# Producing the layer 1 hidden state and the layer 3 update already transposed, with their PE transposes and the `h_one` buffer removed

A Trainium2 kernel in raw Bass, reviewed for correctness before it was run.

## The reference

~~~python
import numpy as np
import jax
import jax.numpy as jnp
def _softmax(x, axis=-1):
    return jax.nn.softmax(x, axis=axis)
def _gelu(x):
    return jax.nn.gelu(x, approximate=True)
def _silu(x):
    return jax.nn.silu(x)
def _sigmoid(x):
    return jax.nn.sigmoid(x)
def _layernorm(x, axis=-1, eps=1e-05):
    m = jnp.mean(x, axis=axis, keepdims=True)
    v = jnp.var(x, axis=axis, keepdims=True)
    return (x - m) / jnp.sqrt(v + eps)
def _scatter_add(tgt, idx, src, axis=0):
    return tgt.at[idx].add(src)
def _segment_sum(src, seg, n):
    return jax.ops.segment_sum(src, seg, n)
kernel_name = 'mk_gnn_resnorm_d4_gnn_r32_6e6a53'
def setup_inputs(seed: int=0):
    np.random.seed(seed)
    _w = jnp.asarray
    def _rec_inputs():
        import jax
        import jax.numpy as jnp
        _gk = jax.random.key(seed)
        x = -0.0009044 + 1 * jax.random.normal(jax.random.fold_in(_gk, 1), (3125, 16), jnp.float32)
        _s = jax.random.randint(jax.random.fold_in(_gk, 2), (50000,), 0, 3125, jnp.int32)
        _d = jax.random.randint(jax.random.fold_in(_gk, 3), (50000,), 0, 3125, jnp.int32)
        _loop = jnp.arange(3125, dtype=jnp.int32)
        src = jnp.concatenate([_s, _d, _loop])
        dst = jnp.concatenate([_d, _s, _loop])
        _o = jnp.argsort(dst, stable=True)
        src = src[_o]
        dst = dst[_o]
        edge_attr_16 = 0.000189758 + 1.00013 * jax.random.normal(jax.random.fold_in(_gk, 13), (103125, 16), jnp.float32)
        edge_attr_8 = -5.3897e-05 + 0.999841 * jax.random.normal(jax.random.fold_in(_gk, 14), (103125, 8), jnp.float32)
        edge_type_230 = jax.random.randint(jax.random.fold_in(_gk, 16), (103125,), 0, 230, jnp.int32)
        edge_type_8 = jax.random.randint(jax.random.fold_in(_gk, 17), (103125,), 0, 8, jnp.int32)
        node_vec1 = -0.00472126 + 0.997171 * jax.random.normal(jax.random.fold_in(_gk, 18), (3125, 1), jnp.float32)
        return (x, src, dst, edge_attr_16, edge_attr_8, edge_type_230, edge_type_8, node_vec1)
    x, src, dst, edge_attr_16, edge_attr_8, edge_type_230, edge_type_8, node_vec1 = _rec_inputs()
    def _L0_gnn_setup():
        import jax, jax.numpy as jnp
        import numpy as np
        N_NODES = 3125
        N_EDGES = 100000
        D_FEAT = 16
        key = jax.random.key(seed)
        k1, k2, k3 = jax.random.split(key, 3)
        x = jax.random.normal(k1, (N_NODES, D_FEAT), dtype=jnp.float32)
        edge_index = jax.random.randint(k2, (2, N_EDGES), 0, N_NODES, dtype=jnp.int64)
        edge_attr = jax.random.normal(k3, (N_EDGES, D_FEAT), dtype=jnp.float32)
        return {'x': x, 'edge_index': edge_index, 'edge_attr': edge_attr}
    _L0_gnn_all = _L0_gnn_setup()
    _L0_gnn_in = {k: v for k, v in _L0_gnn_all.items() if k in ()}
    del _L0_gnn_all
    def _L1_gnn_setup():
        import jax, jax.numpy as jnp
        import numpy as np
        N_NODES = 3125
        N_EDGES = 100000
        NUM_REL = 8
        def _rgcn_layer(x, src, dst, edge_type, W, root, bias):
            out = x @ root + bias
            x_src = x[src]
            for r in range(W.shape[0]):
                mask = (edge_type == r).astype(x.dtype)
                s = jax.ops.segment_sum(x_src * mask[:, None], dst, num_segments=x.shape[0])
                cnt = jax.ops.segment_sum(mask, dst, num_segments=x.shape[0])
                agg = s / jnp.clip(cnt, 1.0)[:, None]
                out = out + agg @ W[r]
            return out
        key = jax.random.key(seed)
        ks = jax.random.split(key, 9)
        x = jax.random.normal(ks[0], (N_NODES, 16), dtype=jnp.float32)
        edge_index = jax.random.randint(ks[1], (2, N_EDGES), 0, N_NODES, dtype=jnp.int32)
        edge_type = jax.random.randint(ks[2], (N_EDGES,), 0, NUM_REL, dtype=jnp.int32)
        s1 = 1.0 / np.sqrt(16.0)
        s2 = 1.0 / np.sqrt(32.0)
        W1 = jax.random.normal(ks[3], (NUM_REL, 16, 32), dtype=jnp.float32) * s1
        root1 = jax.random.normal(ks[4], (16, 32), dtype=jnp.float32) * s1
        b1 = jnp.zeros((32,), dtype=jnp.float32)
        W2 = jax.random.normal(ks[5], (NUM_REL, 32, 16), dtype=jnp.float32) * s2
        root2 = jax.random.normal(ks[6], (32, 16), dtype=jnp.float32) * s2
        b2 = jnp.zeros((16,), dtype=jnp.float32)
        return {'x': x, 'edge_index': edge_index, 'edge_type': edge_type, 'W1': W1, 'root1': root1, 'b1': b1, 'W2': W2, 'root2': root2, 'b2': b2}
    _L1_gnn_all = _L1_gnn_setup()
    _L1_gnn_in = {k: v for k, v in _L1_gnn_all.items() if k in ('W1', 'root1', 'b1', 'W2', 'root2', 'b2')}
    del _L1_gnn_all
    def _L2_gnn_setup():
        import jax, jax.numpy as jnp
        import numpy as np
        C = 0.01
        EPS = 1e-06
        MIN_NORM = 1e-10
        BALL_EPS = 1e-05
        def _norm(x):
            return jnp.sqrt(jnp.clip(jnp.sum(x * x, axis=-1, keepdims=True), MIN_NORM))
        def log_map_zero(x, c):
            sc = jnp.sqrt(c)
            n = _norm(x)
            return jnp.arctanh(jnp.clip(sc * n, -1.0 + BALL_EPS, 1.0 - BALL_EPS)) * x / (sc * n)
        def exp_map_zero(v, c):
            sc = jnp.sqrt(c)
            n = _norm(v)
            return jnp.tanh(sc * n) * v / (sc * n)
        def project_to_ball(x, c):
            n = _norm(x)
            maxn = (1.0 - BALL_EPS) / jnp.sqrt(c)
            return jnp.where(n > maxn, x * (maxn / n), x)
        def mobius_add(x, y, c):
            x2 = jnp.sum(x * x, axis=-1, keepdims=True)
            y2 = jnp.sum(y * y, axis=-1, keepdims=True)
            xy = jnp.sum(x * y, axis=-1, keepdims=True)
            num = (1.0 + 2.0 * c * xy + c * y2) * x + (1.0 - c * x2) * y
            den = 1.0 + 2.0 * c * xy + c * c * x2 * y2
            return num / jnp.clip(den, MIN_NORM)
        N, E, R, D = (50000, 12500, 230, 16)
        key = jax.random.key(seed)
        ks = jax.random.split(key, 8)
        h_hyper = project_to_ball(0.1 * jax.random.normal(ks[0], (N, D), dtype=jnp.float32), C)
        node_norm = jax.random.uniform(ks[1], (N, 1), dtype=jnp.float32)
        xav = float(np.sqrt(2.0 / (D + D)))
        rel_weight = xav * jax.random.normal(ks[2], (R, D, D), dtype=jnp.float32)
        loop_weight = xav * jax.random.normal(ks[3], (D, D), dtype=jnp.float32)
        rel_emb = 0.1 * jax.random.normal(ks[4], (R, D), dtype=jnp.float32)
        src = jax.random.randint(ks[5], (E,), 0, N, dtype=jnp.int32)
        dst = jax.random.randint(ks[6], (E,), 0, N, dtype=jnp.int32)
        etype = jax.random.randint(ks[7], (E,), 0, R, dtype=jnp.int32)
        return {'h_hyper': h_hyper, 'node_norm': node_norm, 'rel_weight': rel_weight, 'loop_weight': loop_weight, 'rel_emb': rel_emb, 'src': src, 'dst': dst, 'etype': etype}
    _L2_gnn_all = _L2_gnn_setup()
    _L2_gnn_in = {k: v for k, v in _L2_gnn_all.items() if k in ('rel_weight', 'loop_weight', 'rel_emb')}
    del _L2_gnn_all
    def _L3_gnn_setup():
        import jax, jax.numpy as jnp
        import numpy as np
        N_NODES = 3125
        N_EDGES = 100000
        D_NODE = 16
        D_EDGE = 8
        D_HIDDEN = 16
        key = jax.random.key(seed)
        ks = jax.random.split(key, 8)
        node_features = jax.random.normal(ks[0], (N_NODES, D_NODE), dtype=jnp.float32)
        edge_attr_e3nn = jax.random.normal(ks[1], (N_EDGES, D_EDGE), dtype=jnp.float32)
        node_attr_scalar_raw = jax.random.normal(ks[2], (N_NODES, 1), dtype=jnp.float32)
        W_msg_tp = jax.random.normal(ks[3], (D_NODE, D_EDGE, D_HIDDEN), dtype=jnp.float32)
        W_msg_lin = jax.random.normal(ks[4], (D_HIDDEN, D_HIDDEN), dtype=jnp.float32)
        W_upd_tp = jax.random.normal(ks[5], (D_NODE, D_HIDDEN, D_HIDDEN), dtype=jnp.float32)
        W_upd_lin = jax.random.normal(ks[6], (D_HIDDEN, D_NODE), dtype=jnp.float32)
        edge_index = jax.random.randint(ks[7], (2, N_EDGES), 0, N_NODES, dtype=jnp.int64)
        return {'node_features': node_features, 'edge_attr_e3nn': edge_attr_e3nn, 'node_attr_scalar_raw': node_attr_scalar_raw, 'W_msg_tp': W_msg_tp, 'W_msg_lin': W_msg_lin, 'W_upd_tp': W_upd_tp, 'W_upd_lin': W_upd_lin, 'edge_index': edge_index}
    _L3_gnn_all = _L3_gnn_setup()
    _L3_gnn_in = {k: v for k, v in _L3_gnn_all.items() if k in ('W_msg_tp', 'W_msg_lin', 'W_upd_tp', 'W_upd_lin')}
    del _L3_gnn_all
    return {'x': x, 'src': src, 'dst': dst, 'edge_attr_16': edge_attr_16, 'edge_attr_8': edge_attr_8, 'edge_type_230': edge_type_230, 'edge_type_8': edge_type_8, 'node_vec1': node_vec1, 'L1_gnn_W1': _L1_gnn_in['W1'], 'L1_gnn_root1': _L1_gnn_in['root1'], 'L1_gnn_b1': _L1_gnn_in['b1'], 'L1_gnn_W2': _L1_gnn_in['W2'], 'L1_gnn_root2': _L1_gnn_in['root2'], 'L1_gnn_b2': _L1_gnn_in['b2'], 'L2_gnn_rel_weight': _L2_gnn_in['rel_weight'], 'L2_gnn_loop_weight': _L2_gnn_in['loop_weight'], 'L2_gnn_rel_emb': _L2_gnn_in['rel_emb'], 'L3_gnn_W_msg_tp': _L3_gnn_in['W_msg_tp'], 'L3_gnn_W_msg_lin': _L3_gnn_in['W_msg_lin'], 'L3_gnn_W_upd_tp': _L3_gnn_in['W_upd_tp'], 'L3_gnn_W_upd_lin': _L3_gnn_in['W_upd_lin']}
def reference(x, src, dst, edge_attr_16, edge_attr_8, edge_type_230, edge_type_8, node_vec1, L1_gnn_W1, L1_gnn_root1, L1_gnn_b1, L1_gnn_W2, L1_gnn_root2, L1_gnn_b2, L2_gnn_rel_weight, L2_gnn_loop_weight, L2_gnn_rel_emb, L3_gnn_W_msg_tp, L3_gnn_W_msg_lin, L3_gnn_W_upd_tp, L3_gnn_W_upd_lin):
    import jax
    import jax.numpy as jnp
    def _L0_gnn_ref(x, edge_index, edge_attr):
        import jax, jax.numpy as jnp
        import numpy as np
        N_NODES = 3125
        N_EDGES = 100000
        D_FEAT = 16
        nb_node = x.shape[0]
        dst = edge_index[1]
        sums = jax.ops.segment_sum(edge_attr, dst, num_segments=nb_node)
        counts = jax.ops.segment_sum(jnp.ones((edge_attr.shape[0],), dtype=edge_attr.dtype), dst, num_segments=nb_node)
        denom = jnp.where(counts > 0, counts, jnp.ones_like(counts))
        return sums / denom[:, None]
    def _L1_gnn_ref(x, edge_index, edge_type, W1, root1, b1, W2, root2, b2):
        import jax, jax.numpy as jnp
        import numpy as np
        N_NODES = 3125
        N_EDGES = 100000
        NUM_REL = 8
        def _rgcn_layer(x, src, dst, edge_type, W, root, bias):
            out = x @ root + bias
            x_src = x[src]
            for r in range(W.shape[0]):
                mask = (edge_type == r).astype(x.dtype)
                s = jax.ops.segment_sum(x_src * mask[:, None], dst, num_segments=x.shape[0])
                cnt = jax.ops.segment_sum(mask, dst, num_segments=x.shape[0])
                agg = s / jnp.clip(cnt, 1.0)[:, None]
                out = out + agg @ W[r]
            return out
        src, dst = (edge_index[0], edge_index[1])
        h = _rgcn_layer(x, src, dst, edge_type, W1, root1, b1)
        h = jax.nn.relu(h)
        h = _rgcn_layer(h, src, dst, edge_type, W2, root2, b2)
        return h
    def _L2_gnn_ref(h_hyper, node_norm, rel_weight, loop_weight, rel_emb, src, dst, etype):
        import jax, jax.numpy as jnp
        import numpy as np
        C = 0.01
        EPS = 1e-06
        MIN_NORM = 1e-10
        BALL_EPS = 1e-05
        def _norm(x):
            return jnp.sqrt(jnp.clip(jnp.sum(x * x, axis=-1, keepdims=True), MIN_NORM))
        def log_map_zero(x, c):
            sc = jnp.sqrt(c)
            n = _norm(x)
            return jnp.arctanh(jnp.clip(sc * n, -1.0 + BALL_EPS, 1.0 - BALL_EPS)) * x / (sc * n)
        def exp_map_zero(v, c):
            sc = jnp.sqrt(c)
            n = _norm(v)
            return jnp.tanh(sc * n) * v / (sc * n)
        def project_to_ball(x, c):
            n = _norm(x)
            maxn = (1.0 - BALL_EPS) / jnp.sqrt(c)
            return jnp.where(n > maxn, x * (maxn / n), x)
        def mobius_add(x, y, c):
            x2 = jnp.sum(x * x, axis=-1, keepdims=True)
            y2 = jnp.sum(y * y, axis=-1, keepdims=True)
            xy = jnp.sum(x * y, axis=-1, keepdims=True)
            num = (1.0 + 2.0 * c * xy + c * y2) * x + (1.0 - c * x2) * y
            den = 1.0 + 2.0 * c * xy + c * c * x2 * y2
            return num / jnp.clip(den, MIN_NORM)
        c = C
        N = h_hyper.shape[0]
        h_tan = log_map_zero(h_hyper, c)
        msg_tan = jnp.einsum('ei,eio->eo', h_tan[src], rel_weight[etype])
        msg_tan = msg_tan + rel_emb[etype]
        msg = exp_map_zero(msg_tan, c)
        en = node_norm[dst, 0]
        norm_sum = jax.ops.segment_sum(en, dst, num_segments=N)
        w = en / (norm_sum[dst] + EPS)
        lam = 2.0 / (1.0 - c * jnp.sum(msg * msg, axis=-1) + EPS)
        wl = w * lam
        numer = jax.ops.segment_sum(wl[:, None] * msg, dst, num_segments=N)
        denom = jax.ops.segment_sum(wl, dst, num_segments=N) + EPS
        h_agg = project_to_ball(numer / denom[:, None], c)
        loop_hyp = exp_map_zero(h_tan @ loop_weight, c)
        h_new = mobius_add(h_agg, loop_hyp, c)
        return h_new
    def _L3_gnn_ref(node_features, edge_attr_e3nn, node_attr_scalar_raw, W_msg_tp, W_msg_lin, W_upd_tp, W_upd_lin, edge_index):
        import jax, jax.numpy as jnp
        import numpy as np
        N_NODES = 3125
        N_EDGES = 100000
        D_NODE = 16
        D_EDGE = 8
        D_HIDDEN = 16
        n_nodes = node_features.shape[0]
        row = edge_index[0]
        col = edge_index[1]
        norm_msg_tp = 1.0 / np.float32(np.sqrt(D_NODE * D_EDGE))
        norm_upd_tp = 1.0 / np.float32(np.sqrt(D_NODE * D_HIDDEN))
        norm_lin = 1.0 / np.float32(np.sqrt(D_HIDDEN))
        x_j = node_features[col]
        m = jnp.einsum('ei,ej,ijh->eh', x_j, edge_attr_e3nn, W_msg_tp) * norm_msg_tp
        m = jax.nn.silu(m)
        m = m @ W_msg_lin * norm_lin
        agg = jax.ops.segment_sum(m, row, num_segments=n_nodes)
        u = jnp.einsum('ni,nh,ihk->nk', node_features, agg, W_upd_tp) * norm_upd_tp
        u = jax.nn.silu(u)
        u = u @ W_upd_lin * norm_lin
        return node_features + u
    edge_index = jnp.stack([src, dst])
    deg = jnp.maximum(jax.ops.segment_sum(jnp.ones(dst.shape, jnp.float32), dst, num_segments=3125), 1.0)
    deg_isqrt = deg ** (-0.5)
    x = _layernorm(x + _L0_gnn_ref(x, edge_index, edge_attr_16), axis=-1)
    x = _layernorm(x + _L1_gnn_ref(x, edge_index, edge_type_8, L1_gnn_W1, L1_gnn_root1, L1_gnn_b1, L1_gnn_W2, L1_gnn_root2, L1_gnn_b2), axis=-1)
    x = _layernorm(x + _L2_gnn_ref(x, deg_isqrt[:, None], L2_gnn_rel_weight, L2_gnn_loop_weight, L2_gnn_rel_emb, src, dst, edge_type_230), axis=-1)
    x = _layernorm(x + _L3_gnn_ref(x, edge_attr_8, node_vec1, L3_gnn_W_msg_tp, L3_gnn_W_msg_lin, L3_gnn_W_upd_tp, L3_gnn_W_upd_lin, edge_index), axis=-1)
    return x
_drawn_inputs = setup_inputs
def setup_inputs(seed=0):
    import zlib
    import numpy as np
    out = dict(_drawn_inputs(seed))
    spreads = {'L1_gnn_b1': (0.0, 0.1), 'L1_gnn_b2': (0.0, 0.1)}
    factors = {'L2_gnn_rel_emb': 3.4}
    for name, (base, spread) in spreads.items():
        noise = np.random.default_rng([zlib.crc32(name.encode()), seed]).standard_normal(out[name].shape)
        drawn = base * np.exp(spread * noise) if base else spread * noise
        out[name] = jnp.asarray(drawn.astype(out[name].dtype))
    for name, factor in factors.items():
        out[name] = (out[name] * factor).astype(out[name].dtype)
    return out
~~~

## The kernel before

This version passed the check below.

Parts that the change does not touch are left out, as marked.

~~~python
from contextlib import ExitStack
import concourse.bass as bass
from concourse import mybir
F32 = mybir.dt.float32
BF16 = mybir.dt.bfloat16
I32 = mybir.dt.int32
ALU = mybir.AluOpType
ACT = mybir.ActivationFunctionType
AX_X = mybir.AxisListType.X
RMAX = bass.bass_isa.ReduceOp.max
P = 128
N_NODES = 3125
N_EDGES = 103125
NW = -(-N_NODES // P)
T = -(-N_EDGES // P)
G = 13
NG = T // G
assert T % G == 0 and NG % 2 == 0
ON_CHIP = {"l1a": 4}
FEED = 3
MAX_ON = max(ON_CHIP.values())
RUN = 3
RUNS = -(-G // RUN)
D = 16
# ... lines 25 to 28 left out
BANK = 512
WIDE = NW * R1 * D
BN = P // R1
NB = P * NW // BN
BW = P // BN
F = D + 1
BANK_B = BANK // F - 1
BANKS_B = -(-NB // BANK_B)
SUMS_B = BANKS_B * BANK_B
# ... lines 38 to 44 left out
NB_HALF = NB // 2
SHIFT0 = P - BN0
SHIFT = P - BN
MOVE = SUMS_B * F
TAB = R2 * D
CH = (TAB + D) // 8
LAST_TAB = TAB - 7 * CH
K1 = D + 1
KX = 3 * K1
KS = 2 * KX
C = 0.01
EPS = 1e-6
MIN_NORM = 1e-10
BALL_EPS = 1e-5
LN_EPS = 1e-5
MAXN = (1.0 - BALL_EPS) / 0.1
SMALL_ATANH = 0.2
SUB = [(0, 7), (7, G)]
def build(nc, x, dst, src, src_flat, tile_first, attr16, attr8, rel230, rel8, w1, root1, b1, w2, root2, b2,
          relw, loopw, relemb, wmsg, wmlin, wupd, wulin, out):
    x_table = nc.dram_tensor("x_table", [P * NW, D], F32, kind="Internal").ap()
    y_table = nc.dram_tensor("y_table", [P * NW * R1, D], F32, kind="Internal").ap()
    t_table = nc.dram_tensor("t_table", [P * NW * R2, D], F32, kind="Internal").ap()
    z_table = nc.dram_tensor("z_table", [P * NW, D], F32, kind="Internal").ap()
    inv_table = nc.dram_tensor("inv_table", [P * NW, R1], F32, kind="Internal").ap()
    lane_rows = nc.dram_tensor("lane_rows", [P, T], BF16, kind="Internal").ap()
    ctx = ExitStack()
    with ctx:
        def sb(name, shape, dt=F32):
            return ctx.enter_context(nc.sbuf_tensor(name, shape, dt))
        def sem(name):
            return ctx.enter_context(nc.semaphore(name))
# ... lines 77 to 91 left out
        first_off = sb("first_off", [P, NG, RUNS], I32)
        big = sb("big", [P, T * D])
        weights_big = sb("weights_big", [P, TAB + D])
        moving = sb("moving", [P, 2, MOVE])
        hot_lane = sb("hot_lane", [P, 2, G, P])
        rows = sb("rows", [P, 2, G, D])
# ... lines 98 to 112 left out
        tick = sb("tick", [P, 1])
        part_i = sb("part_i", [P, 3], I32)
        part_f = sb("part_f", [P, 3 + R1])
        w1_sb = sb("w1_sb", [P, H1])
        root1_sb = sb("root1_sb", [D + 1, H1])
        w2_sb = sb("w2_sb", [H1 + 1, R1 * D + D])
        wmsg_sb = sb("wmsg_sb", [P, D])
        wmlin_sb = sb("wmlin_sb", [D, D])
        wupd_sb = sb("wupd_sb", [P, 2, D])
        wulin_sb = sb("wulin_sb", [D, D])
        stat = sb("stat", [KS, 2, P], BF16)
        tan_part = sb("tan_part", [P, 3, NW, D + 1], BF16)
        xin = sb("xin", [P, NW, D])
        xc = sb("xc", [P, NW, D])
        na = sb("na", [P, NW, D])
        nb = sb("nb", [P, NW, D])
        ncx = sb("ncx", [P, NW, D])
        x_one = sb("x_one", [P, NW, D + 1])
        h_one = sb("h_one", [P, NW, H1 + 1])
        base2 = sb("base2", [P, NW, D])
        loopv = sb("loopv", [P, NW, D])
        inv_key = sb("inv_key", [P, NB])
        deg = sb("deg", [P, NW])
        w_node = sb("w_node", [P, NW])
        nodeT = sb("nodeT", [H1 + 1, NW, P])
        s_ = {n: sb("n_" + n, [P, NW]) for n in ("a", "b", "c", "d", "e", "f", "g", "h")}
        acc = ctx.enter_context(nc.psum_tensor("acc", [P, 7 * BANK], F32))
        misc = ctx.enter_context(nc.psum_tensor("misc", [P, BANK], F32))
        acc_bank = acc[:, :].rearrange("p (b c) -> p b c", c=BANK)
        node_sums = misc[:, 0:NW * F].rearrange("p (w f) -> p w f", f=F)
        sums_0 = moving[0:BN0, 0, 0:NB0 * F0].rearrange("p (b f) -> p b f", f=F0)
        counts_ps = acc[:, BANKS_B0 * BANK:BANKS_B0 * BANK + NW * R1]
        sums_b = moving[:, 0, 0:SUMS_B * F].rearrange("p (b f) -> p b f", f=F)
        acc_src = acc[:, 0:NW * D]
        zt_ps = acc[:, BANK:5 * BANK]
        m_ps = [acc[:, 5 * BANK:5 * BANK + G * D], acc[:, 6 * BANK:6 * BANK + G * D]]
        attr16_sb = big[:, :].rearrange("p (t d) -> p t d", d=D)
        stage = [big[:, 0:TAB], big[:, TAB:2 * TAB]]
        w_rows = weights_big[0:K1, :]
        w_part = [big[0:K1, i * (TAB + D) // 2:(i + 1) * (TAB + D) // 2].bitcast(BF16) for i in range(3)]
        w_high_mid = weights_big[0:KS, 0:(TAB + D) // 2].bitcast(BF16)
        w_low = weights_big[0:KX, (TAB + D) // 2:TAB + D].bitcast(BF16)
        tan_stack = moving[:, 0, 0:NW * KS].rearrange("p (w q) -> p w q", w=NW)
        tan_stack_T = moving[0:KS, 1, 0:NW * P // 2].bitcast(BF16).rearrange("p (w e) -> p w e", w=NW)
        attr8_sb = big[:, 0:T * A8].rearrange("p (t d) -> p t d", d=A8)
        outer_e = [big[:, T * A8 + s * G * P:T * A8 + (s + 1) * G * P] for s in range(2)]
        outer_T = [weights_big[:, s * G * P:(s + 1) * G * P].rearrange("p (k e) -> p k e", e=P) for s in range(2)]
        own = 2 * G * P + T * A8
        hot_T = [big[:, own + s * MAX_ON * P // 2:own + (s + 1) * MAX_ON * P // 2].bitcast(BF16) for s in range(2)]
        own += MAX_ON * P
        lane_row = [big[:, own + s * MAX_ON * P // 2:own + (s + 1) * MAX_ON * P // 2].bitcast(BF16) for s in range(2)]
        own += MAX_ON * P
        all_windows = [big[:, own + s * NW * D:own + (s + 1) * NW * D] for s in range(2)]
        own += 2 * NW * D
        x_part = [big[:, own + i * NW * D // 2:own + (i + 1) * NW * D // 2].bitcast(BF16) for i in range(3)]
        own += 3 * NW * D // 2
        assert own <= T * D
        hot_flat = hot_lane[:, :, :, :].rearrange("p s k e -> p (s k e)")
        flat_i = hot_flat[:, 0:T].bitcast(I32)
        flat_b = hot_flat[:, T:T + T // 2].bitcast(BF16)
        int_a = moving[:, 0, 0:T].bitcast(I32)
        int_b = moving[:, 0, T:2 * T].bitcast(I32)
        int_c = moving[:, 0, 2 * T:3 * T].bitcast(I32)
        int_d = moving[:, 0, 3 * T:4 * T].bitcast(I32)
        int_e = moving[:, 1, 0:T].bitcast(I32)
        int_t = moving[:, 1, T:2 * T].bitcast(I32)
        flt_w = moving[:, 1, 2 * T:3 * T]
        flt_t = moving[:, 1, 3 * T:4 * T]
        flt_u = moving[:, 1, T:2 * T]
        s_edges = sem("edges_loaded")
        s_attr16 = sem("attr16_loaded")
# ... lines 184 to 204 left out
        PH = ("l0", "l1a", "l1b", "l2", "l3")
# ... lines 206 to 263 left out
        COLUMNS = {"l1a": D, "l1b": D, "l2": F}
# ... lines 265 to 277 left out
        def _(sp):
# ... lines 279 to 281 left out
            sp.dma_start(xin[:, :, :].rearrange("p w d -> p (w d)"), x).then_inc(s_edges, 16)
            sp.dma_start(big[:, :], attr16).then_inc(s_attr16, 16)
            sp.dma_start(flat_i, src_flat).then_inc(s_flat, 16)
            sp.wait_ge(s_consts, 1)
# ... lines 286 to 319 left out
            sp.wait_ge(s_table, 2)
            sp.dma_start(y_table.rearrange("(p w) d -> p (w d)", p=P), moving[:, 0, 0:WIDE]).then_inc(s_written, 16)
            t_rows = t_table.rearrange("(p w r) d -> p w (r d)", p=P, w=NW)
            def store(w, s, i):
# ... lines 324 to 328 left out
            sp.wait_ge(s_tabst[1], 16 * (NW // 2))
            sp.dma_start(big[:, 0:T * A8], attr8).then_inc(s_attr8, 16)
            sp.wait_ge(s_table, 3)
            sp.dma_start(z_table.rearrange("(p w) d -> p (w d)", p=P),
# ... lines 333 to 337 left out
        def _(pool):
# ... lines 339 to 341 left out
            nc.gpsimd.iota(part[:, :], [[0, 1]], base=0, channel_multiplier=1,
                           allow_small_or_imprecise_dtypes=True).then_inc(s_iota, 1)
            pool.wait_ge(s_violation, 1)
            nc.gpsimd.partition_all_reduce(flag[:, 1:2], flag[:, 0:1], P, RMAX).then_inc(s_allviol, 1)
# ... lines 346 to 383 left out
        def _(act):
            served = [0]
            def function(out_, in_, func, scale=1.0):
                served[0] += 1
                act.wait_ge(s_toact, served[0])
                nc.scalar.activation(out_, in_, func, scale=scale).then_inc(s_fromact, 1)
            function(s_["g"][:, :], s_["f"][:, :], ACT.Sqrt)
            function(s_["d"][:, :], s_["c"][:, :], ACT.Sqrt)
            function(s_["d"][:, :], s_["c"][:, :], ACT.Sqrt)
            function(s_["c"][:, :], s_["b"][:, :], ACT.Sqrt, scale=C)
            function(s_["g"][:, :], s_["f"][:, :], ACT.Ln)
            def evacuate(w, s, i):
                if later(w):
                    act.wait_ge(s_tabst[s], 16 * i)
                for c in (0, 2, 4, 6):
                    act.wait_ge(s_tabps, 8 * w + c + 1)
                    nc.scalar.copy(stage[s][:, c * CH:(c + 1) * CH], acc[:, c * BANK:c * BANK + CH]).then_inc(s_ev_a, 1)
            windows(act, evacuate)
            function(s_["c"][:, :], s_["b"][:, :], ACT.Sqrt, scale=C)
            function(s_["d"][:, :], s_["c"][:, :], ACT.Tanh)
            def hyperbolic(g, s, i):
                act.wait_ge(s_norm, g + 1)
# ... lines 406 to 408 left out
            pairs(act, hyperbolic)
            function(s_["c"][:, :], s_["b"][:, :], ACT.Sqrt)
            function(s_["d"][:, :], s_["c"][:, :], ACT.Sqrt)
            def last_layer(g, s, i):
                if later(g):
                    act.wait_ge(s_mps, g - 1)
                act.wait_ge(s_trans, g + 1)
                for c in range(0, G, 4):
                    n = min(4, G - c)
                    last = nc.scalar.copy(outer_T[s][:, c:c + n, :].rearrange("p k e -> p (k e)"),
                                          zt_ps[:, c * P:(c + n) * P])
                last.then_inc(s_outT, 1)
                act.wait_ge(s_mps, g + 1)
                if later(g):
                    act.wait_ge(s_ready["l3"], 2 * (g - 1))
                nc.scalar.activation(msg[:, s, :, 0:D], m_ps[s].rearrange("p (k d) -> p k d", d=D), ACT.Silu,
                                     scale=float((D * A8) ** -0.5)).then_inc(s_silu, 1)
            pairs(act, last_layer)
            function(nb[:, :, :], misc[:, 0:NW * D].rearrange("p (w d) -> p w d", d=D), ACT.Silu,
                     scale=float((D * D) ** -0.5))
            function(s_["d"][:, :], s_["c"][:, :], ACT.Sqrt)
        @block.vector
        def _(dve):
            V = nc.vector
            steps = [0]
            asked = [0]
            def link(ins):
                steps[0] += 1
                ins.then_inc(s_dve, 1)
                dve.wait_ge(s_dve, steps[0])
            def to_act(ins):
                asked[0] += 1
                ins.then_inc(s_toact, 1)
                dve.wait_ge(s_fromact, asked[0])
            def bc(ap, n):
                return ap[:, :, None].to_broadcast([P, ap.shape[1], n])
            def layer_norm(v):
                link(V.reduce_sum(s_["a"][:, :], v, AX_X))
                link(V.tensor_scalar(s_["a"][:, :], s_["a"][:, :], 1.0 / D, None, ALU.mult))
                link(V.tensor_tensor(na[:, :, :], v, bc(s_["a"], D), ALU.subtract))
                link(V.tensor_tensor(ncx[:, :, :], na[:, :, :], na[:, :, :], ALU.mult))
                link(V.reduce_sum(s_["b"][:, :], ncx[:, :, :], AX_X))
                to_act(V.tensor_scalar(s_["c"][:, :], s_["b"][:, :], 1.0 / D, LN_EPS, ALU.mult, ALU.add))
                link(V.reciprocal(s_["e"][:, :], s_["d"][:, :]))
                link(V.tensor_tensor(xc[:, :, :], na[:, :, :], bc(s_["e"], D), ALU.mult))
            link(V.memset(zeros[:, :], 0.0))
            link(V.memset(w2_sb[:, :], 0.0))
            link(V.memset(x_one[:, :, :], 1.0))
            link(V.memset(h_one[:, :, :], 1.0))
            V.memset(weights_big[:, TAB:], 0.0).then_inc(s_consts, 1)
            dve.wait_ge(s_iota, 1)
            V.tensor_scalar(ident[:, :], lane[:, :], part[:, 0:1], None, ALU.is_equal).then_inc(s_topose, 1)
            dve.wait_ge(s_edges, 6 * 16)
            def bits(to, ids, op, n):
                link(V.tensor_scalar(int_t, ids, n, None, op))
                link(V.tensor_copy(to, int_t))
            SHR = ALU.arith_shift_right
            bits(dst_key[:, :], int_a, ALU.bitwise_and, BN - 1)
            bits(dst_blk[:, :], int_a, SHR, BN.bit_length() - 1)
            bits(flt_w, int_e, SHR, BN.bit_length() - 1)
            bits(dst_key0[:, :], int_a, ALU.bitwise_and, BN0 - 1)
            bits(dst_blk0[:, :], int_a, SHR, BN0.bit_length() - 1)
            bits(src_row[:, :], int_a, ALU.bitwise_and, P - 1)
            bits(flt_t, int_a, SHR, P.bit_length() - 1)
            link(V.scalar_tensor_tensor(dst_row[:, :], src_row[:, :], float(NW), flt_t, ALU.mult, ALU.add))
            bits(src_lane[:, :], int_b, ALU.bitwise_and, P - 1)
            bits(src_win[:, :], int_b, SHR, P.bit_length() - 1)
# ... lines 476 to 521 left out
            NORM_STEPS = 11
            def norms(s, g, base):
# ... lines 524 to 530 left out
                step(V.reduce_sum(col["ss"][:, :], sq_e[:, :, :], AX_X))
                V.tensor_scalar(col["ssc"][:, :], col["ss"][:, :], MIN_NORM, None, ALU.max).then_inc(s_norm, 1)
                dve.wait_ge(s_tanh, 2 * g + 2)
                step(V.reciprocal(col["rz"][:, :], col["z"][:, :]))
# ... lines 535 to 703 left out
            def split_features():
# ... lines 705 to 710 left out
                ins.then_inc(s_xpart, 1)
            def to_tensor(ins):
                posed[0] += 1
                ins.then_inc(s_topose, 1)
# ... lines 715 to 729 left out
            firsts_0 = sums_0.rearrange("p (k b) f -> p k b f", k=BANKS_B0)[:, 1:, 0, :]
            to_tensor(V.tensor_tensor(firsts_0, firsts_0,
                                      acc_bank[0:BN0, 0:BANKS_B0 - 1, BANK_B0 * F0:(BANK_B0 + 1) * F0], ALU.add))
            counts = counts_ps.rearrange("p (w r) -> p w r", r=R1)
            link(V.reduce_sum(deg[:, :], counts, AX_X))
            to_act(V.tensor_scalar(s_["f"][:, :], deg[:, :], 1.0, None, ALU.max))
            link(V.reciprocal(s_["h"][:, :], s_["f"][:, :]))
            link(V.tensor_tensor(na[:, :, :], misc[:, 0:NW * D].rearrange("p (w d) -> p w d", d=D), bc(s_["h"], D), ALU.mult))
            link(V.tensor_tensor(nb[:, :, :], na[:, :, :], xin[:, :, :], ALU.add))
            link(V.reciprocal(s_["g"][:, :], s_["g"][:, :]))
            link(V.tensor_tensor(s_["f"][:, :], s_["g"][:, :], deg[:, :], ALU.mult))
            link(V.tensor_scalar(s_["f"][:, :], s_["f"][:, :], EPS, None, ALU.add))
            link(V.reciprocal(s_["f"][:, :], s_["f"][:, :]))
            link(V.tensor_tensor(w_node[:, :], s_["g"][:, :], s_["f"][:, :], ALU.mult))
            layer_norm(nb[:, :, :])
            V.tensor_copy(x_one[:, :, 0:D], xc[:, :, :]).then_inc(s_table, 1)
            split_features()
            link(V.tensor_scalar(inv_rel[:, :, :], counts, 1.0, None, ALU.max))
            V.reciprocal(inv_rel[:, :, :], inv_rel[:, :, :]).then_inc(s_inv, 1)
            dve.wait_ge(s_inv, 1)
            V.memset(tick[:, :], 0.0).then_inc(s_sumread, 1)
            dve.wait_ge(s_weights, 14 * 16)
            for i in range(3):
                V.tensor_copy(w_part[i], w_rows).then_inc(s_wsplit, 1)
                if i < 2:
                    dve.wait_ge(s_wsplit, i + 1)
                    link(V.tensor_tensor(w_rows, w_rows, w_part[i], ALU.subtract))
            messages("l1a")
            V.scalar_tensor_tensor(gather_row[:, :], src_row[:, :], float(R1), rel_f[:, :], ALU.mult, ALU.add
                                   ).then_inc(s_index, 1)
            to_tensor(sums_out(2))
            means = moving[:, 0, 0:WIDE].rearrange("p (w r d) -> p w r d", r=R1, d=D)
            for r in range(R1):
                last = V.tensor_tensor(means[:, :, r, :], rel_ps(r).rearrange("p (w d) -> p w d", d=D),
                                       inv_rel[:, :, r][:, :, None].to_broadcast([P, NW, D]), ALU.mult)
            to_tensor(last)
            to_tensor(V.tensor_copy(moving[:, 1, 0:WIDE], acc[:, 0:NW * P]))
            to_tensor(V.tensor_copy(nodeT[0:D + 1, :, :].rearrange("p w e -> p (w e)"), acc[0:D + 1, 0:NW * P]))
            h_ps = acc[:, 0:NW * H1].rearrange("p (w f) -> p w f", f=H1)
            to_tensor(V.tensor_scalar(h_one[:, :, 0:H1], h_ps, 0.0, None, ALU.max))
            to_tensor(V.tensor_copy(nodeT[0:H1 + 1, :, :].rearrange("p w e -> p (w e)"), acc[0:H1 + 1, 0:NW * P]))
            V.tensor_copy(flat(base2[:, :, :]), misc[:, 0:NW * D])
            V.tensor_copy(moving[:, 0, 0:WIDE], acc[:, 0:WIDE]).then_inc(s_table, 1)
            dve.wait_ge(s_table, 2)
            to_tensor(V.memset(tick[:, :], 0.0))
            link(V.tensor_copy(inv_key[:, :], misc[:, 0:NB]))
            dve.wait_ge(s_written, 32)
            messages("l1b")
            V.scalar_tensor_tensor(gather_row[:, :], src_row[:, :], float(R2), rel230_f[:, :], ALU.mult, ALU.add
                                   ).then_inc(s_index, 1)
            link(sums_out(3))
            to_tensor(V.tensor_tensor(means_b, sums_b[:, 0:NB, 0:D], inv_key[:, :, None].to_broadcast([P, NB, D]), ALU.mult))
            link(V.tensor_tensor(flat(nb[:, :, :]), misc[:, 0:NW * D], flat(base2[:, :, :]), ALU.add))
            link(V.tensor_tensor(nb[:, :, :], nb[:, :, :], xc[:, :, :], ALU.add))
            layer_norm(nb[:, :, :])
            link(V.tensor_tensor(na[:, :, :], xc[:, :, :], xc[:, :, :], ALU.mult))
            link(V.reduce_sum(s_["a"][:, :], na[:, :, :], AX_X))
            to_act(V.tensor_scalar(s_["b"][:, :], s_["a"][:, :], MIN_NORM, None, ALU.max))
            link(V.tensor_scalar(s_["d"][:, :], s_["c"][:, :], 1.0 - BALL_EPS, -1.0 + BALL_EPS, ALU.min, ALU.max))
            link(V.tensor_scalar(s_["e"][:, :], s_["d"][:, :], 1.0, None, ALU.add))
            link(V.tensor_scalar(s_["a"][:, :], s_["d"][:, :], -1.0, 1.0, ALU.mult, ALU.add))
# ... lines 791 to 808 left out
            for q in range(6):
                last = V.tensor_copy(tan_stack[:, :, q * K1:(q + 1) * K1], tan_part[:, q % 3, :, :])
            to_tensor(last)
            V.tensor_copy(tan_stack_T.rearrange("p w e -> p (w e)"), acc[0:KS, 0:NW * P]).then_inc(s_tangent, 1)
            def evacuate(w, s, i):
                if later(w):
                    dve.wait_ge(s_tabst[s], 16 * i)
                for c in (1, 3, 5):
                    dve.wait_ge(s_tabps, 8 * w + c + 1)
                    V.tensor_copy(stage[s][:, c * CH:(c + 1) * CH], acc[:, c * BANK:c * BANK + CH]).then_inc(s_ev_v, 1)
                dve.wait_ge(s_tabps, 8 * w + 8)
                V.tensor_copy(loopv[:, bass.ds(w, 1), :].rearrange("p o d -> p (o d)"), misc[:, LAST_TAB:CH])
                V.tensor_copy(stage[s][:, 7 * CH:TAB], misc[:, 0:LAST_TAB]).then_inc(s_ev_v, 1)
            windows(dve, evacuate)
            dve.wait_ge(s_ev_v, 4 * NW)
            link(V.tensor_tensor(na[:, :, :], loopv[:, :, :], loopv[:, :, :], ALU.mult))
            link(V.reduce_sum(s_["a"][:, :], na[:, :, :], AX_X))
            to_act(V.tensor_scalar(s_["b"][:, :], s_["a"][:, :], MIN_NORM, None, ALU.max))
            to_act(V.memset(tick[:, :], 0.0))
            link(V.reciprocal(s_["c"][:, :], s_["c"][:, :]))
# ... lines 829 to 859 left out
            link(V.tensor_tensor(na[:, :, :], loopv[:, :, :], bc(s_["a"], D), ALU.mult))
            link(V.tensor_tensor(nb[:, :, :], nb[:, :, :], na[:, :, :], ALU.add))
            link(V.tensor_tensor(nb[:, :, :], nb[:, :, :], bc(s_["f"], D), ALU.mult))
            link(V.tensor_tensor(nb[:, :, :], nb[:, :, :], xc[:, :, :], ALU.add))
            layer_norm(nb[:, :, :])
            V.memset(tick[:, :], 0.0).then_inc(s_table, 1)
            dve.wait_ge(s_table, 3)
# ... lines 867 to 877 left out
            def by_src(g, s):
# ... lines 879 to 886 left out
                for q, (k0, k1) in enumerate(SUB):
                    if not_first(g):
                        dve.wait_ge(s_used["l3"], 2 * g - 1 + q)
                    n = k1 - k0
                    V.tensor_tensor(moving[:, q, 0:n * NW * D].rearrange("p (k w d) -> p k w d", w=NW, d=D),
                                    hot_src[:, k0:k1, :][:, :, :, None].to_broadcast([P, n, NW, D]),
                                    msg[:, s, k0:k1, 0:D][:, :, None, :].to_broadcast([P, n, NW, D]), ALU.mult
# ... lines 894 to 896 left out
                if later(g):
                    by_src(g - 2, s)
            pairs(dve, last_layer, peel=4)
            by_src(NG - 2, 0)
            by_src(NG - 1, 1)
            dve.wait_ge(s_summed, 5)
            lin = float(D ** -0.5)
            to_tensor(V.tensor_copy(flat(nb[:, :, :]), acc_src))
            to_tensor(V.tensor_copy(nodeT[0:D, :, :].rearrange("p w e -> p (w e)"), acc[0:D, 0:NW * P]))
            link(V.tensor_scalar(flat(na[:, :, :]), misc[:, 0:NW * D], lin, None, ALU.mult))
            pair_of = moving[:, :, :].rearrange("p s m -> p (s m)")[:, 0:NW * D * D]
            to_tensor(V.tensor_tensor(pair_of.rearrange("p (w i h) -> p w i h", i=D, h=D),
                                      xc[:, :, :, None].to_broadcast([P, NW, D, D]),
                                      na[:, :, None, :].to_broadcast([P, NW, D, D]), ALU.mult))
            to_tensor(V.tensor_copy(big[:, 0:NW * P], acc[:, 0:NW * P]))
            to_tensor(V.tensor_copy(big[:, NW * P:2 * NW * P], acc[:, 0:NW * P]))
            to_act(V.memset(tick[:, :], 0.0))
            to_tensor(V.memset(tick[:, :], 0.0))
            to_tensor(V.tensor_copy(nodeT[0:D, :, :].rearrange("p w e -> p (w e)"), acc[0:D, 0:NW * P]))
            link(V.tensor_scalar(flat(nb[:, :, :]), misc[:, 0:NW * D], lin, None, ALU.mult))
            link(V.scalar_tensor_tensor(nb[:, :, :], xc[:, :, :], 2.0, nb[:, :, :], ALU.mult, ALU.add))
            layer_norm(nb[:, :, :])
            V.memset(tick[:, :], 0.0).then_inc(s_out, 1)
        @block.tensor
        def _(pe):
            M = nc.tensor
            pe.wait_ge(s_topose, 1)
            pe.wait_ge(s_flag, 1)
            narrow = pe.value_load(flag_i[0:1, 0:1], min_val=0, max_val=1)
            turn = [1]
            loads = [0]
            def clear(banks):
                for b in range(banks):
                    M.matmul(acc[:, b * BANK:(b + 1) * BANK], zeros[:, 0:P], zeros[:, :], start=True, stop=True)
            def add(to, lanes, mv):
                return M.matmul(to, lanes, mv, start=False, stop=False, skip_group_check=True)
            def close():
                M.matmul(acc[:, 0:P], zeros[:, 0:P], zeros[:, 0:P], start=False, stop=True,
                         skip_group_check=True).then_inc(s_summed, 1)
            def on_chip(ph, g, s, k):
                n = ON_CHIP[ph]
# ... lines 938 to 941 left out
                for i in range(3):
                    last = M.matmul(misc[:, 0:NW * D], hot_T[s][:, k * P:(k + 1) * P], x_part[i],
                                    start=(i == 0), stop=(i == 2))
                last.then_inc(s_allw[ph], 1)
            def scatter_first():
                def near_group(g, s, i):
                    loads[0] += 1
                    first = [pe.alloc_register(f"first_column_{loads[0]}_{k}") for k in range(RUNS)]
                    pe.load(first, first_off0[0:1, bass.ds(g, 1), :])
                    cols = [pe.snap(r, donate=True, min_val=0, max_val=BANKS_B0 * BANK - 2 * F0) for r in first]
                    pe.wait_ge(s_ready["l0"], g + 1)
                    for k in range(G):
                        last = add(acc[0:BN0, bass.ds(cols[k // RUN], 2 * F0)], hot_lane[:, s, k, 0:BN0],
                                   near0(s)[:, k, :, :].rearrange("p b f -> p (b f)"))
                    last.then_inc(s_used["l0"], 1)
# ... lines 957 to 970 left out
            def scatter(ph):
# ... lines 972 to 997 left out
                def wide_group(g, s, i):
                    for k in range(on):
                        on_chip(ph, g, s, k)
                    for k in range(G):
                        pe.wait_ge(s_wready[ph], G * g + k + 1)
                        mv = wide((s * G + k) % 2)
                        for b in range(BANKS_B):
                            n = min(BANK_B, NB - b * BANK_B)
                            to = acc_bank[:, b, 0:n * F].rearrange("p (b f) -> p b f", f=F)
                            last = add(to[:, :, 0:f], hot_lane[:, s, k, :], mv[:, b * BANK_B:b * BANK_B + n, 0:f])
# ... lines 1008 to 1016 left out
            def to_nodes(to, of, r):
# ... lines 1018 to 1020 left out
                return last
            def operand_ready():
                turn[0] += 1
                pe.wait_ge(s_topose, turn[0])
            def transposes(block_of, n):
                for w in range(NW):
                    last = M.transpose(acc[0:n, w * P:(w + 1) * P], block_of(w), ident[:, :])
                last.then_inc(s_posed, 1)
            scatter_first()
            operand_ready()
            for to, c0, c1 in ((misc[:, 0:NW * D], 0, D), (counts_ps, D, F0)):
                for b in range(BW0):
                    last = M.matmul(to, select0[:, SHIFT0 - BN0 * b:SHIFT0 - BN0 * b + P],
                                    sums_0[:, b:NB0:BW0, c0:c1], start=(b == 0), stop=(b == BW0 - 1))
            last.then_inc(s_posed, 1)
            pe.wait_ge(s_sumread, 1)
            pe.wait_ge(s_xpart, 1)
            scatter("l1a")
            pe.wait_ge(s_weights, 14 * 16)
            operand_ready()
            for r in range(R1):
                last = to_nodes(rel_ps(r), totals_b, r)
            last.then_inc(s_posed, 1)
            operand_ready()
            transposes(lambda w: moving[:, 0, w * P:(w + 1) * P], P)
            operand_ready()
            transposes(lambda w: x_one[:, w, :], D + 1)
            operand_ready()
            for w in range(NW):
                h_w = acc[:, w * H1:(w + 1) * H1]
                M.matmul(h_w, moving[:, 1, w * P:(w + 1) * P], w1_sb[:, :], start=True, stop=False)
                last = M.matmul(h_w, nodeT[0:D + 1, w, :], root1_sb[:, :], start=False, stop=True)
            last.then_inc(s_posed, 1)
            operand_ready()
            transposes(lambda w: h_one[:, w, :], H1 + 1)
            operand_ready()
            for w in range(NW):
                M.matmul(acc[:, w * P:(w + 1) * P], nodeT[0:H1 + 1, w, :], w2_sb[:, 0:R1 * D], start=True, stop=True)
                last = M.matmul(misc[:, w * D:(w + 1) * D], nodeT[0:H1 + 1, w, :], w2_sb[:, R1 * D:], start=True, stop=True)
            last.then_inc(s_posed, 1)
            operand_ready()
            pe.wait_ge(s_invld, 16)
            for j in range(2):
                last = M.transpose(misc[:, j * NB_HALF:(j + 1) * NB_HALF], inv_T[:, j, :], ident[0:NB_HALF, 0:NB_HALF])
            last.then_inc(s_posed, 1)
            scatter("l1b")
            operand_ready()
            to_nodes(misc[:, 0:NW * D], means_b, R1).then_inc(s_posed, 1)
            operand_ready()
            transposes(lambda w: tan_stack[:, w, :], KS)
            pe.wait_ge(s_wstack, 16 * 9)
            def table(w, s, i):
                pe.wait_ge(s_stat, w + 1)
                for c in range(8):
                    if not_first(w):
                        if c % 2:
                            pe.wait_ge(s_ev_v, 4 * (w - 1) + c // 2 + 1)
                        else:
                            pe.wait_ge(s_ev_a, 4 * (w - 1) + c // 2 + 1)
                    to = misc[:, 0:CH] if c == 7 else acc[:, c * BANK:c * BANK + CH]
                    M.matmul(to, stat[:, s, :], w_high_mid[:, c * CH:(c + 1) * CH], start=True, stop=False)
                    M.matmul(to, stat[0:KX, s, :], w_low[:, c * CH:(c + 1) * CH], start=False, stop=True
                             ).then_inc(s_tabps, 1)
            windows(pe, table)
            pe.wait_ge(s_sumread, 2)
            scatter("l2")
            operand_ready()
            to_nodes(misc[:, 0:NW * F], sums_b, R1).then_inc(s_posed, 1)
            clear(1)
            def transpose_outer(g, s):
# ... lines 1091 to 1096 left out
            def message(g, s):
# ... lines 1098 to 1100 left out
                for k in range(G):
                    last = M.matmul(m_ps[s][:, k * D:(k + 1) * D], outer_T[s][:, k, :], wmsg_sb[:, :],
                                    start=True, stop=True)
                last.then_inc(s_mps, 1)
            def add_by_src(g, s):
                for q, (k0, k1) in enumerate(SUB):
                    pe.wait_ge(s_ready["l3"], 2 * g + q + 1)
                    for k in range(k0, k1):
                        last = add(acc_src, hot_lane[:, s, k, :],
                                   moving[:, q, (k - k0) * NW * D:(k - k0 + 1) * NW * D])
                    last.then_inc(s_used["l3"], 1)
            def last_layer(g, s, i):
                transpose_outer(g, s)
                if later(g):
                    add_by_src(g - 2, s)
                message(g, s)
            pairs(pe, last_layer, peel=4)
            add_by_src(NG - 2, 0)
            add_by_src(NG - 1, 1)
            close()
            operand_ready()
            transposes(lambda w: nb[:, w, :], D)
            operand_ready()
            for w in range(NW):
                last = M.matmul(misc[:, w * D:(w + 1) * D], nodeT[0:D, w, :], wmlin_sb[:, :], start=True, stop=True)
            last.then_inc(s_posed, 1)
            operand_ready()
            pairs_flat = moving[:, :, :].rearrange("p s m -> p (s m)")
            transposes(lambda w: pairs_flat[:, w * P:(w + 1) * P], P)
            operand_ready()
            transposes(lambda w: pairs_flat[:, (NW + w) * P:(NW + w + 1) * P], P)
            operand_ready()
            for w in range(NW):
                for half in range(2):
                    j = 2 * w + half
                    last = M.matmul(misc[:, w * D:(w + 1) * D], big[:, j * P:(j + 1) * P], wupd_sb[:, half, :],
                                    start=(half == 0), stop=(half == 1))
            last.then_inc(s_posed, 1)
            operand_ready()
            transposes(lambda w: nb[:, w, :], D)
            operand_ready()
            for w in range(NW):
                last = M.matmul(misc[:, w * D:(w + 1) * D], nodeT[0:D, w, :], wulin_sb[:, :], start=True, stop=True)
            last.then_inc(s_posed, 1)
def kernel(x, src, dst, edge_attr_16, edge_attr_8, edge_type_230, edge_type_8, node_vec1, L1_gnn_W1, L1_gnn_root1,
           L1_gnn_b1, L1_gnn_W2, L1_gnn_root2, L1_gnn_b2, L2_gnn_rel_weight, L2_gnn_loop_weight, L2_gnn_rel_emb,
           L3_gnn_W_msg_tp, L3_gnn_W_msg_lin, L3_gnn_W_upd_tp, L3_gnn_W_upd_lin):
    import numpy as np
    import concourse.bacc as bacc
    from concourse.bass_utils import run_bass_kernel_spmd
    def edges(a, fill):
        a = np.asarray(a)
        pad = np.full((P * T - N_EDGES,) + a.shape[1:], fill, a.dtype)
        a = np.concatenate([a, pad]).reshape(T, P, -1)
        return np.ascontiguousarray(a.transpose(1, 0, 2).reshape(P, -1))
    def nodes(a):
        a = np.asarray(a)
        a = np.concatenate([a, np.zeros((P * NW - N_NODES, a.shape[1]), a.dtype)]).reshape(NW, P, -1)
# ... lines 1159 to 1167 left out
    arrays = {
        "x": nodes(x), "src_flat": flat(src), "dst": dst_e, "src": edges(src, past), "tile_first": run_first,
        "attr16": edges(edge_attr_16, 0), "attr8": edges(edge_attr_8, 0),
        "rel230": edges(edge_type_230, 0), "rel8": edges(edge_type_8, 0),
        "w1": np.asarray(L1_gnn_W1).reshape(R1 * D, H1), "root1": np.asarray(L1_gnn_root1),
        "b1": np.asarray(L1_gnn_b1).reshape(1, H1),
        "w2": np.ascontiguousarray(np.asarray(L1_gnn_W2).transpose(1, 0, 2).reshape(H1, R1 * D)),
        "root2": np.asarray(L1_gnn_root2), "b2": np.asarray(L1_gnn_b2).reshape(1, D),
        "relw": np.ascontiguousarray(relw.transpose(1, 0, 2).reshape(D, TAB)),
# ... lines 1177 to 1179 left out
    }
    nc = bacc.Bacc("TRN2", target_bir_lowering=False, num_devices=1)
    args = {k: nc.dram_tensor("in_" + k, a.shape, mybir.dt.from_np(a.dtype), kind="ExternalInput").ap()
            for k, a in arrays.items()}
    out = nc.dram_tensor("out", [P, NW * D], F32, kind="ExternalOutput").ap()
# ... lines 1185 to 1189 left out
~~~

## The change

Two places computed a node-major result in PSUM, evacuated it, transposed it on the tensor engine and evacuated it again, only to use it as the next matmul's stationary operand. The change swaps the operands, so the weights are stationary and up to four node windows stream as one 512-column moving operand, and the result lands feature-major in `acc`. ReLU (VectorE) and SiLU (ScalarE) then write straight into `nodeT`. The bias row that came from `h_one` is now a constant row 32 of `nodeT`, set once at the start.

~~~diff
--- before.py
+++ after.py
@@ -127,9 +127,8 @@
         na = sb("na", [P, NW, D])
         nb = sb("nb", [P, NW, D])
         ncx = sb("ncx", [P, NW, D])
         x_one = sb("x_one", [P, NW, D + 1])
-        h_one = sb("h_one", [P, NW, H1 + 1])
         base2 = sb("base2", [P, NW, D])
         loopv = sb("loopv", [P, NW, D])
         inv_key = sb("inv_key", [P, NB])
         deg = sb("deg", [P, NW])
@@ -423,9 +422,9 @@
                     act.wait_ge(s_ready["l3"], 2 * (g - 1))
                 nc.scalar.activation(msg[:, s, :, 0:D], m_ps[s].rearrange("p (k d) -> p k d", d=D), ACT.Silu,
                                      scale=float((D * A8) ** -0.5)).then_inc(s_silu, 1)
             pairs(act, last_layer)
-            function(nb[:, :, :], misc[:, 0:NW * D].rearrange("p (w d) -> p w d", d=D), ACT.Silu,
+            function(nodeT[0:D, :, :].rearrange("p w e -> p (w e)"), acc[0:D, 0:NW * P], ACT.Silu,
                      scale=float((D * D) ** -0.5))
             function(s_["d"][:, :], s_["c"][:, :], ACT.Sqrt)
         @block.vector
         def _(dve):
@@ -453,9 +452,9 @@
                 link(V.tensor_tensor(xc[:, :, :], na[:, :, :], bc(s_["e"], D), ALU.mult))
             link(V.memset(zeros[:, :], 0.0))
             link(V.memset(w2_sb[:, :], 0.0))
             link(V.memset(x_one[:, :, :], 1.0))
-            link(V.memset(h_one[:, :, :], 1.0))
+            link(V.memset(nodeT[H1:H1 + 1, :, :], 1.0))
             V.memset(weights_big[:, TAB:], 0.0).then_inc(s_consts, 1)
             dve.wait_ge(s_iota, 1)
             V.tensor_scalar(ident[:, :], lane[:, :], part[:, 0:1], None, ALU.is_equal).then_inc(s_topose, 1)
             dve.wait_ge(s_edges, 6 * 16)
@@ -764,11 +763,10 @@
                                        inv_rel[:, :, r][:, :, None].to_broadcast([P, NW, D]), ALU.mult)
             to_tensor(last)
             to_tensor(V.tensor_copy(moving[:, 1, 0:WIDE], acc[:, 0:NW * P]))
             to_tensor(V.tensor_copy(nodeT[0:D + 1, :, :].rearrange("p w e -> p (w e)"), acc[0:D + 1, 0:NW * P]))
-            h_ps = acc[:, 0:NW * H1].rearrange("p (w f) -> p w f", f=H1)
-            to_tensor(V.tensor_scalar(h_one[:, :, 0:H1], h_ps, 0.0, None, ALU.max))
-            to_tensor(V.tensor_copy(nodeT[0:H1 + 1, :, :].rearrange("p w e -> p (w e)"), acc[0:H1 + 1, 0:NW * P]))
+            to_tensor(V.tensor_scalar(nodeT[0:H1, :, :].rearrange("p w e -> p (w e)"), acc[0:H1, 0:NW * P],
+                                      0.0, None, ALU.max))
             V.tensor_copy(flat(base2[:, :, :]), misc[:, 0:NW * D])
             V.tensor_copy(moving[:, 0, 0:WIDE], acc[:, 0:WIDE]).then_inc(s_table, 1)
             dve.wait_ge(s_table, 2)
             to_tensor(V.memset(tick[:, :], 0.0))
@@ -911,9 +909,8 @@
             to_tensor(V.tensor_copy(big[:, 0:NW * P], acc[:, 0:NW * P]))
             to_tensor(V.tensor_copy(big[:, NW * P:2 * NW * P], acc[:, 0:NW * P]))
             to_act(V.memset(tick[:, :], 0.0))
             to_tensor(V.memset(tick[:, :], 0.0))
-            to_tensor(V.tensor_copy(nodeT[0:D, :, :].rearrange("p w e -> p (w e)"), acc[0:D, 0:NW * P]))
             link(V.tensor_scalar(flat(nb[:, :, :]), misc[:, 0:NW * D], lin, None, ALU.mult))
             link(V.scalar_tensor_tensor(nb[:, :, :], xc[:, :, :], 2.0, nb[:, :, :], ALU.mult, ALU.add))
             layer_norm(nb[:, :, :])
             V.memset(tick[:, :], 0.0).then_inc(s_out, 1)
@@ -1045,15 +1042,15 @@
             transposes(lambda w: moving[:, 0, w * P:(w + 1) * P], P)
             operand_ready()
             transposes(lambda w: x_one[:, w, :], D + 1)
             operand_ready()
-            for w in range(NW):
-                h_w = acc[:, w * H1:(w + 1) * H1]
-                M.matmul(h_w, moving[:, 1, w * P:(w + 1) * P], w1_sb[:, :], start=True, stop=False)
-                last = M.matmul(h_w, nodeT[0:D + 1, w, :], root1_sb[:, :], start=False, stop=True)
+            for w in range(0, NW, 4):
+                n = min(4, NW - w)
+                h_w = acc[0:H1, w * P:(w + n) * P]
+                M.matmul(h_w, w1_sb[:, :], moving[:, 1, w * P:(w + n) * P], start=True, stop=False)
+                last = M.matmul(h_w, root1_sb[:, :], nodeT[0:D + 1, w:w + n, :].rearrange("p w e -> p (w e)"),
+                                start=False, stop=True)
             last.then_inc(s_posed, 1)
-            operand_ready()
-            transposes(lambda w: h_one[:, w, :], H1 + 1)
             operand_ready()
             for w in range(NW):
                 M.matmul(acc[:, w * P:(w + 1) * P], nodeT[0:H1 + 1, w, :], w2_sb[:, 0:R1 * D], start=True, stop=True)
                 last = M.matmul(misc[:, w * D:(w + 1) * D], nodeT[0:H1 + 1, w, :], w2_sb[:, R1 * D:], start=True, stop=True)
@@ -1129,16 +1126,15 @@
             transposes(lambda w: pairs_flat[:, w * P:(w + 1) * P], P)
             operand_ready()
             transposes(lambda w: pairs_flat[:, (NW + w) * P:(NW + w + 1) * P], P)
             operand_ready()
-            for w in range(NW):
+            halves = big[:, 0:2 * NW * P].rearrange("p (w h e) -> p w h e", h=2, e=P)
+            for w in range(0, NW, 4):
+                n = min(4, NW - w)
                 for half in range(2):
-                    j = 2 * w + half
-                    last = M.matmul(misc[:, w * D:(w + 1) * D], big[:, j * P:(j + 1) * P], wupd_sb[:, half, :],
-                                    start=(half == 0), stop=(half == 1))
+                    last = M.matmul(acc[0:D, w * P:(w + n) * P].rearrange("p (w e) -> p w e", e=P),
+                                    wupd_sb[:, half, :], halves[:, w:w + n, half, :], start=(half == 0), stop=(half == 1))
             last.then_inc(s_posed, 1)
-            operand_ready()
-            transposes(lambda w: nb[:, w, :], D)
             operand_ready()
             for w in range(NW):
                 last = M.matmul(misc[:, w * D:(w + 1) * D], nodeT[0:D, w, :], wulin_sb[:, :], start=True, stop=True)
             last.then_inc(s_posed, 1)
~~~

## The check

The check is the build for the chip, then a run in the instruction-level simulator with its race detector on. The run must end, and the outputs must be finite and agree with the reference within bounds. The ways it can end:

A. it passes
B. a data race: two accesses to the same memory (SBUF, PSUM or DRAM) that nothing orders, a PSUM bank conflict among them
C. a semaphore race: a wait that different increments can meet, or an increment or clear that is not ordered with a wait and can change what the wait sees
D. deadlock or hang: instructions wait on each other for ever, whether the build finds the cycle, the simulator stops, or the run times out
E. NaN or inf turns up in an output or on the way
F. wrong values: finite, but they differ from the reference by more than the check allows
G. a read of memory that was never written or still holds another tile's data, or an access out of bounds
H. the build refuses the kernel: no space, an operand or instruction that the hardware rules do not allow, or a check of the builder such as low-precision accumulation
I. the chip stops the program with an error

## The review, before the run

Sizes: NW = 25, P = 128, D = 16, H1 = 32. NW*P = 3200 columns of `acc`, which is banks 0 to 5 and 128 columns of bank 6.

**Handshake counts (the riskiest part).** `to_tensor` raises `s_topose` and waits on `s_posed`; `operand_ready` waits on `s_topose`.
- Layer 1: VectorE now makes five requests from `sums_out(2)` to the ReLU. PE answers with `to_nodes`, transposes of `moving`, transposes of `x_one`, the hidden matmul and the `w2_sb` matmuls. One request, one `operand_ready` and one `s_posed` are gone together.
- Layer 3: the requests are nb, nodeT, pair_of, two copies into big, then the tick memset. PE answers with the nb transposes, wmlin, two pair transposes, wupd and wulin. That is six against six.
- `s_toact` and `s_fromact` keep their counts. The replaced memset is still one `link`, so `s_dve` is unchanged.

**Row 32 of `nodeT`.** `V.memset(nodeT[H1:H1 + 1, :, :], 1.0)` starts at partition 32, a quadrant boundary. Later visible writes cover `0:D + 1`, `0:H1` or `0:D`, so the ones survive until the `w2_sb` matmuls read `nodeT[0:H1 + 1, w, :]`. The memset is linked, and PE sees it through later `s_topose` increments. Rows 17 to 31 are filled by the ReLU before that read. For `root1_sb`, the ones still arrive in row 16 from `x_one`.

**Layer 1 matmul.** `w1_sb` [128, 32] against `moving` [128, 512] gives [32, 512]. `root1_sb` [17, 32] against `nodeT` [17, 512] gives the same shape. Each `h_w` starts on a multiple of 512 fp32, so it fills exactly one bank. The tail w = 24 writes 128 columns of bank 6. The start/accumulate pair is adjacent, so no other `start` clears its written bits.

**WAR on `nodeT`.** The ReLU overwrites rows that the `root1_sb` matmul reads. VectorE issues it only after `s_posed` from the last matmul, and PE completes matmuls in order. The next writes to `acc` wait for the ReLU's `s_topose`.

**Layer 3 matmul.** Pair block j holds window j//2, half j%2. `big[:, 0:2 * NW * P]` viewed as `(w h e)` with h=2 gives j = 2w + h, the same index as the old loop. Moving and output are both [.., n, 128], within one bank. The last copy into `big` has completed before `operand_ready` passes, and the earlier copy was already signalled.

**SiLU.** ScalarE reads `acc[0:D, 0:NW * P]` after `s_posed` → VectorE → `s_toact`. All 3200 columns of rows 0 to 15 have been written. One instruction reads seven banks. The Trainium skill's "ScalarE: Activation LUTs" page allows a 4K PSUM free size, so 3200 fits. Its write to `nodeT[0:D]` follows the wmlin reads by several handshakes. VectorE waits on `s_fromact` before the tick that releases wulin, so PE reads finished data. wulin writes only `misc`, whose wmlin contents VectorE consumed earlier, so no bank is shared with the ScalarE read.

**`nb`.** It no longer holds SiLU output. It is transposed early, then rewritten from `misc` before the residual, so nothing stale is read.

**Space and numerics.** `h_one` frees 3300 bytes per partition. All operands stay fp32 with the same contractions, and ReLU, SiLU and scale are the same.

**Least trusted.** The omitted regions come first: a leftover `h_one` use, a write to row 32, or an absolute wait on `s_posed` or `s_topose` would break this. Apart from PE's first wait, `pe.wait_ge(s_topose, 1)`, which comes before all these handshakes, the visible code keeps these counters relative, and it reaches `h_one` only on the removed lines. Second is the seven-bank ScalarE read, though VectorE already read the same range in the passing version.

Chances: A 93%, B 1.5%, C 0.5%, D 1%, E 0.5%, F 1%, G 0.5%, H 1.5%, I 0.5%.

Forecast: A

## The result

The version passed the check.

## Which parts matter

Each of these was run through the same check:

- the change without its part at lines 131 to 131 (from `h_one = sb("h_one", [P, NW, H1 + 1])`) of the kernel before: passed the check

## Why

The version passed. The argument rests on the printed lines, since no run isolates either operand swap.

**Handshakes.** Each removed transpose took one `to_tensor` on VectorE and one `operand_ready()` plus one `s_posed` increment on PE.
- In layer 1, five requests from `to_tensor(sums_out(2))` through the ReLU meet five PE steps: `to_nodes`, two sets of transposes, the hidden matmuls and the `w2_sb` matmuls.
- In layer 3, six requests from the `acc_src` copy through the last tick meet six PE steps.
- Dropping only the VectorE copy and keeping the PE `transposes(lambda w: nb[:, w, :], D)` would have left PE one request short, and so waiting for ever at the last step (not run).

**The bias row.** Layer 1's second matmul reads `nodeT[0:H1 + 1, w, :]`. In the printed lines, row 32 now comes only from `link(V.memset(nodeT[H1:H1 + 1, :, :], 1.0))`. The printed writes before that read cover rows 0 to 16 and 0 to 31, so the ones survive. A ReLU over `0:H1 + 1` would have replaced them with whatever row 32 of `acc` held, and the bias would have been wrong (not run).

**Banks.** With a step of 4, each `h_w` is 4 × 128 = 512 fp32 columns and starts on a multiple of 512, which is one bank. The tail has `n` = 1. The start and accumulate matmuls of each slice are adjacent, so no other `start=True` clears the bits between them. A step of 5 would have crossed a bank (not run).

**Pair order.** The copies into `big` place block j at `j * P`. The old loop used `j = 2 * w + half`. The view `"p (w h e) -> p w h e"` with `h=2` gives the same index. An `(h w e)` view would have paired each `wupd_sb` half with the wrong block in all but one window and given finite wrong values (not run).

**ScalarE in the chain.** The order is as follows:
1. PE finishes the `wupd_sb` matmuls and raises `s_posed`.
2. VectorE passes its wait and issues `to_act(V.memset(tick[:, :], 0.0))`.
3. ScalarE reads `acc[0:D, 0:NW * P]` and writes `nodeT[0:D, ...]`.
4. VectorE waits on `s_fromact`, and only then raises the request that lets PE read `nodeT` for `wulin_sb`.

The closing matmuls write `misc`, not `acc`. VectorE had already consumed the earlier `misc` contents in the linked `tensor_scalar` into `na`. The `nodeT` rows that SiLU overwrites were last read by the `wmlin_sb` matmuls, several handshakes before.

**WAR on `nodeT` in layer 1.** The ReLU overwrites rows 0 to 16, which the `root1_sb` matmuls read. It is issued after the wait that belongs to the preceding `to_tensor`, and the increment sits on the last of those matmuls.

**What the evidence settles.** The one run with a part left out kept the `h_one` allocation and passed, so the freed 3300 bytes per partition were not needed to fit. The waiting line of `to_tensor` is left out above. That it waits on `s_posed` is read from how PE raises that semaphore. The pass is consistent with it.

## On a chip

The build accepted the change, but nothing was run on a chip. The Trainium skill, "ScalarE: Activation LUTs", says activation functions are spline tables with per-function error budgets, so SiLU's error on hardware is open, as it was before the change. The one ScalarE read across seven banks of `acc` is kept apart from PE writes by the semaphore chain in the code, and its behaviour on silicon is not shown.

## The review in hindsight

The forecast was right. The deciding step was counting both handshake chains after the removal, "Layer 1: VectorE now makes five requests" and "That is six against six", since an unequal removal was the likeliest slip. The bias row check closed the second risk by listing every visible write range of `nodeT` against row 32. The index check `j = 2w + h` closed the main route to wrong values. The remaining doubt was placed first on lines left out above, which could not be read, and second on the seven-bank ScalarE read, and the small chances given were reasonable. No real flaw shows in the reasoning.

## What to carry to other kernels

When a transpose between two matmuls is removed by swapping operands, count requests and answers on every engine that took part, because one producer step and one consumer step must go together. Check that a constant row formerly carried by the removed buffer has a new source and that no later write covers it. Check that each widened output slice stays within 512 fp32 columns of one PSUM bank, and that any new view of the moving operand gives the same index as the old loop.
